# A change to a kernel

A Trainium2 kernel in raw Bass. Each change is traced through the code before it is run; then its result is given, and at the end why.

## The inputs

From the reference program:

~~~python
kernel_name = 'mk_decoder_postln_d1_seqx_r8_1fe567'
~~~

The reference program's inputs, by name, type and shape:

~~~text
x: float32 [32, 128, 128]
ctx_1024: float32 [32, 128, 128]
fside_BxS2_0: float32 [32, 128]
L0_attn_ln0_w: float32 [128]
L0_attn_ln0_b: float32 [128]
L0_attn_ln1_w: float32 [4, 128]
L0_attn_ln1_b: float32 [4, 128]
L0_attn_ln2_w: float32 [4, 128]
L0_attn_ln2_b: float32 [4, 128]
L0_attn_time_decay: float32 [4, 128]
L0_attn_time_first: float32 [4, 128]
L0_attn_tmk: float32 [4, 128]
L0_attn_tmv: float32 [4, 128]
L0_attn_tmr: float32 [4, 128]
L0_attn_Wk: float32 [4, 128, 128]
L0_attn_Wv: float32 [4, 128, 128]
L0_attn_Wr: float32 [4, 128, 128]
L0_attn_Wo: float32 [4, 128, 128]
L0_attn_cmk: float32 [4, 128]
L0_attn_cmr: float32 [4, 128]
L0_attn_Wck: float32 [4, 512, 128]
L0_attn_Wcv: float32 [4, 128, 512]
L0_attn_Wcr: float32 [4, 128, 128]
L0_xattn_Wq: float32 [128, 128]
L0_xattn_Wk: float32 [128, 128]
L0_xattn_Wv: float32 [128, 128]
L0_xattn_Wo: float32 [128, 128]
L0_ffn_router_W: float32 [2, 128, 6]
L0_ffn_router_b: float32 [2, 6]
L0_ffn_gate_bias: float32 [2, 6]
L0_ffn_exp_Wup: float32 [6, 128, 128]
L0_ffn_exp_bup: float32 [6, 128]
L0_ffn_exp_Wg: float32 [6, 128, 128]
L0_ffn_exp_bg: float32 [6, 128]
L0_ffn_exp_Wdown: float32 [6, 128, 128]
L0_ffn_exp_bdown: float32 [6, 128]
L0_ffn_share_Wup: float32 [128, 256]
L0_ffn_share_bup: float32 [256]
L0_ffn_share_Wg: float32 [128, 128]
L0_ffn_share_bg: float32 [128]
L0_ffn_share_Wdown: float32 [128, 128]
L0_ffn_share_bdown: float32 [128]
L0_ffn_norm_w: float32 [2, 128]
~~~

## The kernel

This version passes the check below. Parts that the changes do not touch are left out, as marked.

~~~python
from contextlib import ExitStack
import concourse.bass as bass
from concourse import mybir
P = 128
LAYERS = 4
ROWS = 4
N = ROWS * P
PAD = P + 1
STREAMS = 2
# ... lines 10 to 16 stand in the diff
FF = 4
EPS = 1e-5
RMS_EPS = 1e-6
FAR = -1e38
TOP = 40.0
F32 = mybir.dt.float32
# ... lines 23 to 26 left out
VEC = {name: 4 * n for n, name in enumerate(
    ["ln1_w", "ln1_b", "ln2_w", "ln2_b", "decay", "first", "tmk", "tmv", "tmr", "cmk", "cmr"])}
VEC_BUP, VEC_SBUP, VEC_BG, VEC_SBG, VEC_N = 44, 50, 52, 58, 59
# ... lines 30 to 32 left out
ROW_N = ROW_GB + ROUNDS * EXPERTS
WROWS = 2 * EXPERTS + SHARED
SIGNALS = [
# ... lines 36 to 48 stand in the diff
            return ctx.enter_context(nc.sbuf_tensor(name, shape, dt))
# ... lines 50 to 56 stand in the diff
        ROWB = sb("ROWB", [P, ROW_N])
        BDOWN = sb("BDOWN", [WROWS, P])
        CONST = sb("CONST", [P, P + 64])
        IDENT = CONST[:, 0:P]
# ... lines 61 to 67 stand in the diff
        ZTOP = sb("ZTOP", [P, LAYERS])
        WPAD = sb("WPAD", [P, LAYERS, ROWS * PAD])
        HALF = sb("HALF", [P, ROWS])
# ... lines 71 to 78 left out
        dh = per_stream("dh", [P, ROWS, P])
        mr = per_stream("mr", [P, N])
        mk = per_stream("mk", [P, N])
        mv = per_stream("mv", [P, N])
        sr = per_stream("sr", [P, N])
# ... lines 84 to 90 left out
        num = per_stream("num", [P, ROWS, P])
        kf = per_stream("kf", [P, FF, N])
        stats = per_stream("stats", [P, ROWS, 6])
        mvar = per_stream("mvar", [P, ROWS, 2])
        veps = per_stream("veps", [P, ROWS])
        rstd = per_stream("rstd", [P, ROWS])
        msq = per_stream("msq", [P, ROWS])
# ... lines 98 to 106 stand in the diff
        gt = per_stream("gt", [P, ROWS, EXPERTS])
        bi = per_stream("bi", [P, ROWS, EXPERTS])
        cmp1 = per_stream("cmp1", [P, ROWS, EXPERTS * EXPERTS])
# ... lines 110 to 113 left out
        whi = per_stream("whi", [P, ROWS, EXPERTS], F32R)
        ps = [ctx.enter_context(nc.psum_tensor(f"ps{s}", [P, 4, N], F32)) for s in range(STREAMS)]
        def inner(t):
# ... lines 117 to 125 stand in the diff
        zz = [inner(t) for t in pp]
        bhi = lo
        wT = [t[0:WROWS, :] for t in hi]
        xa = xn
# ... lines 130 to 140 stand in the diff
        setup = {n: ctx.enter_context(nc.semaphore("set_" + n)) for n in
                 ("loads", "dup_loads", "pads", "consts", "own", "half", "wx", "we")}
        w_loaded = [ctx.enter_context(nc.semaphore(f"w_loaded{l}")) for l in range(LAYERS)]
        sig = {n: [ctx.enter_context(nc.semaphore(f"{n}{s}")) for s in range(STREAMS)] for n in SIGNALS}
        dve_own = [ctx.enter_context(nc.semaphore(f"dve_own{s}")) for s in range(STREAMS)]
# ... lines 146 to 151 left out
        def load_x(sp, s, first):
            sp.dma_start(x0[s][:, :, :], xs[bass.ds(first, ROWS), :, :].rearrange("b t c -> t b c")).then_inc(
                sig["x_loaded"][s], 16)
        steps = [0, 0]
        def done(s, ins):
            ins.then_inc(dve_own[s], 1)
            steps[s] += 1
            return steps[s]
# ... lines 160 to 168 left out
        def ahead_norm(dve, s):
# ... lines 170 to 177 left out
            row = ROWB[:, ROW_LN0B:ROW_LN0B + P].unsqueeze(1).broadcast_to([P, ROWS, P])
# ... lines 179 to 184 left out
        with nc.Block() as block:
            @block.sync
            def _(sp):
                for s in range(STREAMS):
                    load_x(sp, s, s * ROWS)
# ... lines 190 to 198 stand in the diff
            def _(act):
                for l in range(LAYERS):
                    if l == 1:
                        act.wait_ge(setup["loads"], 16 * 3)
                    act.dma_start(W[:, LAYER_W * l:LAYER_W * (l + 1), :], wl[:, LAYER_W * l:LAYER_W * (l + 1), :]
                                  ).then_inc(w_loaded[l], 16)
                act.dma_start(WX[:, :, :], wx).then_inc(setup["wx"], 16)
                act.dma_start(WE[:, :, :], we).then_inc(setup["we"], 16)
                nc.scalar.activation(NEGW[:, :], VECS[:, VEC["decay"]:VEC["decay"] + LAYERS], ACT.Exp).then_inc(
                    setup["own"], 1)
            @block.vector
            def _(dve):
                nc.vector.memset(HALF[:, :], -0.5).then_inc(setup["half"], 1)
# ... lines 212 to 214 left out
                dve.wait_ge(setup["loads"], 16 * 3)
# ... lines 216 to 218 left out
                nc.vector.tensor_copy(ONES2[:, :], CONST[:, P + 38:P + 39].broadcast_to([P, P]))
                nc.vector.tensor_copy(WSEL[:, :], CONST[0:WROWS, P + 40:P + 40 + EXPERTS])
                nc.vector.tensor_scalar(ZTOP[:, :], VECS[:, VEC["first"]:VEC["first"] + LAYERS], -1.0, TOP,
                                        ALU.mult, ALU.add)
                for s in range(STREAMS):
                    nc.vector.memset(wts[s][:, :, 2 * EXPERTS:WROWS], 1.0)
                dve.wait_ge(setup["own"], 1)
                dve.wait_ge(setup["pads"], 1)
                for l in range(LAYERS):
                    nc.vector.tensor_scalar(WPAD[:, l, :], WPAD[:, l, :], NEGW[:, l:l + 1], None,
                                            ALU.subtract).then_inc(setup["consts"], 1)
# ... lines 230 to 240 stand in the diff
                pool.wait_ge(setup["half"], 1)
                for s in range(STREAMS):
                    ahead_root(pool, s, 1)
                for s in range(STREAMS):
# ... lines 245 to 253 stand in the diff
                    ahead_root(pool, s, 2)
        nc.all_engine_barrier(sems_to_clear=range(used[0].num, used[-1].num + 1))
        with nc.Fori(0, PAIRS) as pair:
            with nc.Block() as block:
                both = range(STREAMS)
                @block.sync
                def _(sp):
                    for s in both:
                        first = pair * (STREAMS * ROWS) + s * ROWS
                        sp.dma_start(ctxs[s][:, :], ctxT[:, bass.ds(first * P, N)]).then_inc(
                            sig["ctx_loaded"][s], 16)
                        sp.dma_start(kbias[s][:, :], biasT[:, bass.ds(first, ROWS)]).then_inc(
                            sig["bias_loaded"][s], 16)
                    for s in both:
                        first = pair * (STREAMS * ROWS) + s * ROWS
                        sp.wait_ge(sig["cv"][s], LAYERS)
                        sp.dma_start(brow[s][:, :], bias_rows[:, bass.ds(first * P, N)]).then_inc(
                            sig["bias_loaded"][s], 16)
                    for s in both:
                        sp.wait_ge(sig["var"][s], 2 * LAYERS)
                        load_x(sp, s, pair * (STREAMS * ROWS) + (STREAMS + s) * ROWS)
                    for s in both:
                        first = pair * (STREAMS * ROWS) + s * ROWS
                        sp.wait_ge(sig["xn"][s], 2 * LAYERS + 4)
                        sp.dma_start(out[bass.ds(first, ROWS), :, :].rearrange("b t c -> t b c"), xn[s][:, :, :]
                                     ).then_inc(sig["stored"][s], 16)
                    for s in both:
                        sp.wait_ge(sig["stored"][s], 16)
                @block.gpsimd
                def _(pool):
                    norms = 2 * LAYERS + 1 + ROUNDS + 1
                    order = []
                    for time_mix, channel_mix in slots():
                        order += [part[0] for part in (time_mix, channel_mix) if part]
                    seen = [0, 0]
                    def root(s):
                        seen[s] += 1
                        pool.wait_ge(sig["var"][s], seen[s])
                        nc.gpsimd.tensor_tensor(rstd[s][:, :], veps[s][:, :], HALF[:, :], ALU.pow).then_inc(
# ... lines 293 to 309 stand in the diff
                        if n < 2:
                            for s in both:
                                ahead_root(pool, s, n + 1)
                @block.tensor
                def _(pe):
                    def transposes(s, src, bank):
                        for b in range(ROWS):
                            last = nc.tensor.transpose(ps[s][:, bank, b * P:(b + 1) * P], src[s][:, b, :], IDENT)
                        return last
                    def token_major(s, src, w, bank, first=True, stop=True):
                        for b in range(ROWS):
                            last = nc.tensor.matmul(ps[s][:, bank, b * P:(b + 1) * P], src[:, b * P:(b + 1) * P], w,
                                                    start=first and b == 0, stop=stop, skip_group_check=True)
                        return last
                    def product(s, w, src, bank, start=True, stop=True):
                        return nc.tensor.matmul(ps[s][:, bank, :], w, src, start=start, stop=stop)
                    def features(c, m, f):
                        product(c, W[:, LAYER_W * m + WCK + f, :], mk[c][:, :], f).then_inc(sig["kf"][c], 1)
# ... lines 328 to 330 left out
                    for time_mix, channel_mix in slots():
# ... lines 332 to 341 left out
                        if time_mix:
                            pe.wait_ge(w_loaded[l], 16)
                            pe.wait_ge(sig["mixed"][s], 3 * l + 1)
                            product(s, W[:, w + WK, :], mk[s][:, :], 1).then_inc(sig["k_ready"][s], 1)
# ... lines 346 to 348 left out
                            product(s, W[:, w + WV, :], mv[s][:, :], 2).then_inc(sig["v_ready"][s], 1)
# ... lines 350 to 354 left out
                        if channel_mix:
# ... lines 356 to 359 left out
                            token_major(c, mr[c], W[:, v + WCR, :], 0).then_inc(sig["cr"][c], 1)
                            features_out(c, m, 0)
                            features_out(c, m, 1)
                        if time_mix:
                            pe.wait_ge(sig["rwkv"][s], l + 1)
                            token_major(s, num[s][:, :, :].rearrange("p b t -> p (b t)"), W[:, w + WO, :], 0).then_inc(
                                sig["wo"][s], 1)
# ... lines 367 to 380 stand in the diff
                        pe.wait_ge(sig["ctx_loaded"][s], 16)
                        product(s, WX[:, 1, :], ctxs[s][:, :], 2).then_inc(sig["kT"][s], 1)
                        token_major(s, ctxs[s], WX[:, 2, :], 3).then_inc(sig["vT"][s], 1)
                    for s in both:
                        pe.wait_ge(sig["xn"][s], 2 * LAYERS + 1)
                        transposes(s, xn, 0).then_inc(sig["xT"][s], 1)
# ... lines 387 to 411 stand in the diff
                        for g in range(4):
                            parts = slice(32 * g, 32 * g + 2)
# ... lines 414 to 420 stand in the diff
                                            IDENT).then_inc(sig["mT"][s], 1)
                    def scores_by_key(s, b):
                        pe.wait_ge(sig["mT_out"][s], b + 1)
                        for g in range(4):
                            parts = slice(32 * g, 32 * g + GROUPS)
# ... lines 426 to 443 stand in the diff
                            scores_by_query(s, b)
                        for s in both:
                            turn_maxima(s, b)
                            scores_by_key(s, b)
# ... lines 448 to 457 stand in the diff
                            if j == 0:
                                pe.wait_ge(sig["xn"][s], 2 * LAYERS + 2)
                            else:
# ... lines 461 to 477 left out
                        for s in both:
                            for b in range(ROWS):
                                last = nc.tensor.matmul(ps[s][:, 2, b * EXPERTS:(b + 1) * EXPERTS],
# ... lines 481 to 483 left out
                            last.then_inc(sig["gate"][s], 1)
                        gate(0)
                        up(1)
                        for u in range(UNITS):
                            n = UNITS * j + u
                            if u == SHARED:
                                for s in both:
                                    pe.wait_ge(sig["w_split"][s], j + 1)
                                    for b in range(ROWS):
                                        last = nc.tensor.transpose(ps[s][0:WROWS, 2, b * P:(b + 1) * P], wts[s][:, b, :],
                                                                   IDENT)
                                    last.then_inc(sig["wT"][s], 1)
# ... lines 496 to 511 left out
                        for s in both:
                            for b in range(ROWS):
                                last = nc.tensor.matmul(ps[s][:, 3, b * P:(b + 1) * P],
# ... lines 515 to 518 left out
                def _(act):
# ... lines 520 to 529 left out
                    def square(c, m, f):
                        act.wait_ge(sig["relu"][c], FF * m + f + 1)
                        nc.scalar.activation(kf[c][:, f, :], kf[c][:, f, :], ACT.Square).then_inc(
                            sig["squared"][c], 1)
                    for time_mix, channel_mix in slots():
# ... lines 535 to 540 left out
                        if time_mix:
                            act.wait_ge(sig["k_ready"][s], l + 1)
                            nc.scalar.activation(inner(kp[s]), ps[s][:, 1, :].rearrange("p (b t) -> p b t", t=P),
                                                 ACT.Identity).then_inc(sig["kp"][s], 1)
                            act.wait_ge(sig["r_ready"][s], l + 1)
                            nc.scalar.activation(sr[s][:, :], ps[s][:, 3, :], ACT.Sigmoid).then_inc(sig["sr"][s], 1)
# ... lines 547 to 549 left out
                        if time_mix:
                            nc.scalar.preload_act_table_set("natural_log_exp_and_others")
                            act.wait_ge(sig["args"][s], 3 * l + 1)
                            nc.scalar.activation(inner(cc[s]), inner(cc[s]), ACT.Exp).then_inc(sig["decays"][s], 1)
                            act.wait_ge(sig["args"][s], 3 * l + 2)
                            nc.scalar.activation(inner(aa[s]), inner(aa[s]), ACT.Exp, scale=-1.0).then_inc(
                                sig["decays"][s], 1)
                            act.wait_ge(sig["args"][s], 3 * l + 3)
                            nc.scalar.activation(zz[s], zz[s], ACT.Exp, bias=vecs("first", l)).then_inc(
# ... lines 559 to 567 left out
                        if time_mix:
                            act.wait_ge(sig["den"][s], l + 1)
                            nc.scalar.activation(den[s][:, :, :], den[s][:, :, :], ACT.Ln).then_inc(
                                sig["act_own"][s], 1)
                            act.wait_ge(sig["act_own"][s], l + 1)
                            nc.scalar.activation(den[s][:, :, :], den[s][:, :, :], ACT.Exp, scale=-1.0).then_inc(
                                sig["inv"][s], 1)
                        if channel_mix:
# ... lines 576 to 578 left out
                            nc.scalar.activation(sr[c][:, :], ps[c][:, 0, :], ACT.Sigmoid).then_inc(sig["sig"][c], 1)
                    for s in both:
# ... lines 581 to 609 stand in the diff
                        act.wait_ge(sig["bias_loaded"][s], 32)
                        if b:
                            act.wait_ge(sig["pv"][s], b)
                        nc.scalar.activation(probs[s][:, :, :].rearrange("p a b -> p (a b)"),
# ... lines 614 to 645 stand in the diff
                            nc.scalar.activation(xT[s][:, :], ps[s][:, 0, :], ACT.Identity).then_inc(sig["h"][s], 1)
                        def up_out(u):
                            n = UNITS * j + u
                            at = VEC_SBUP + u if u < SHARED else VEC_BUP + u - SHARED
                            for s in both:
# ... lines 651 to 653 left out
                                nc.scalar.activation(h_e[s][u % 2], ps[s][:, 0, :], ACT.Identity,
                                                     bias=VECS[:, at:at + 1]).then_inc(sig["h_out"][s], 1)
                        up_out(0)
                        for u in range(UNITS):
                            n = UNITS * j + u
                            at = VEC_SBG if u < SHARED else VEC_BG + u - SHARED
                            for s in both:
                                act.wait_ge(sig["g_ready"][s], n + 1)
                                nc.scalar.activation(silu_e[s][u % 2], ps[s][:, 1, :], ACT.Silu,
                                                     bias=VECS[:, at:at + 1]).then_inc(sig["silu"][s], 1)
                            if u < UNITS - 1:
                                up_out(u + 1)
                            if u == 0:
                                for s in both:
                                    act.wait_ge(sig["gate_max"][s], j + 1)
                                    nc.scalar.activation(gt[s][:, :, :], gt[s][:, :, :], ACT.Exp).then_inc(
                                        sig["gate_exp"][s], 1)
                            if u == SHARED:
                                for s in both:
                                    act.wait_ge(sig["wT"][s], j + 1)
                                    nc.scalar.activation(wT[s], ps[s][0:WROWS, 2, :], ACT.Identity).then_inc(
                                        sig["wT_out"][s], 1)
                @block.vector
                def _(dve):
# ... lines 678 to 680 left out
                    def need(s, n):
                        dve.wait_ge(dve_own[s], n)
# ... lines 683 to 698 left out
                    def normed(s, dst, src):
                        norms[s] += 1
                        dve.wait_ge(sig["rstd"][s], norms[s])
                        for b in range(ROWS):
                            last = nc.vector.tensor_scalar(dst[s][:, b, :], src[s][:, b, :], mvar[s][:, b, 0:1],
# ... lines 704 to 715 left out
                    for time_mix, channel_mix in slots():
                        if time_mix:
# ... lines 718 to 720 left out
                            else:
                                for b in range(ROWS):
                                    last = nc.vector.tensor_scalar(
# ... lines 724 to 740 left out
                        if time_mix:
# ... lines 742 to 772 left out
                            dve.wait_ge(sig["sr"][s], l + 1)
# ... lines 774 to 776 left out
                            dve.wait_ge(sig["inv"][s], l + 1)
                            need(s, n_sr)
                            nc.vector.tensor_tensor(num[s][:, :, :], num[s][:, :, :], den[s][:, :, :],
                                                    ALU.mult).then_inc(sig["rwkv"][s], 1)
                        if time_mix:
                            dve.wait_ge(sig["wo"][s], l + 1)
# ... lines 783 to 786 left out
                        if channel_mix:
# ... lines 788 to 793 left out
                            if m == LAYERS - 1:
                                need(c, done(c, nc.vector.tensor_tensor(x[c][:, :, :], x[c][:, :, :], x0[c][:, :, :],
# ... lines 796 to 799 left out
                    for s in both:
                        dve.wait_ge(sig["bias_loaded"][s], 32)
                        need(s, done(s, nc.vector.tensor_scalar(brow[s][:, :], brow[s][:, :], HEAD ** 0.5, None,
                                                                ALU.mult)))
                        need(s, done(s, nc.vector.tensor_copy(bhi[s][:, :], brow[s][:, :])))
                        need(s, done(s, nc.vector.tensor_scalar(bhi[s][:, :], bhi[s][:, :].bitcast(F32), PART, None,
# ... lines 806 to 827 stand in the diff
                                                ps[s][:, :, :].rearrange("p g (t k) -> p g t k", k=P),
                                                AX.X, ALU.max).then_inc(sig["s_max"][s], 1)
                    def maxima_to_blocks(s, b):
                        dve.wait_ge(sig["mT"][s], b + 1)
                        nc.vector.tensor_tensor(mT[s][:, :, :],
# ... lines 833 to 847 stand in the diff
                            x[s][:, :, :], xa[s][:, :, :], ps[s][:, 1, :].rearrange("p (b t) -> p b t", t=P), ALU.add)))
                        variances(s, x, EPS)
                    for s in both:
                        normed(s, xa, x).then_inc(sig["xn"][s], 1)
                    for j in range(ROUNDS):
                        rb = ROWB[:, ROW_RB + j * EXPERTS:ROW_RB + (j + 1) * EXPERTS].unsqueeze(1).broadcast_to(
                            [P, ROWS, EXPERTS])
                        gb = ROWB[:, ROW_GB + j * EXPERTS:ROW_GB + (j + 1) * EXPERTS].unsqueeze(1).broadcast_to(
                            [P, ROWS, EXPERTS])
                        for s in both:
# ... lines 858 to 884 left out
                            nc.vector.tensor_tensor(gt[s][:, :, :], gt[s][:, :, :],
                                                    gmax[s][:, :].unsqueeze(2).broadcast_to([P, ROWS, EXPERTS]),
                                                    ALU.subtract).then_inc(sig["gate_max"][s], 1)
                        for u in range(UNITS):
# ... lines 889 to 912 left out
                            if u >= SHARED:
                                for s in both:
                                    need(s, halves[s])
                                    dve.wait_ge(sig["wb"][s], EXPERTS * j + u - SHARED + 1)
                                    nc.vector.tensor_tensor(t_e[s][u % 2], t_e[s][u % 2], ps[s][:, 2, :],
                                                            ALU.mult).then_inc(sig["t_out"][s], 1)
# ... lines 919 to 934 left out
                        for s in both:
                            norms[s] += 1
                            dve.wait_ge(sig["rstd"][s], norms[s])
                            for b in range(ROWS):
                                last = nc.vector.scalar_tensor_tensor(
                                    x[s][:, b, :], x[s][:, b, :], rstd[s][:, b:b + 1],
                                    ROWB[:, ROW_NORM + j * P:ROW_NORM + (j + 1) * P], ALU.mult, ALU.mult)
                            last.then_inc(sig["x_new"][s], 1)
# ... lines 943 to 949 left out
            nc.all_engine_barrier(sems_to_clear=range(used[0].num, used[-1].num + 1))
def kernel(**inputs):
    import numpy as np
# ... lines 953 to 955 left out
    a = {k: np.asarray(v) for k, v in inputs.items()}
# ... lines 957 to 960 left out
        return [w[:, i:i + P] for i in range(0, w.shape[1], P)]
    wl = []
# ... lines 963 to 974 stand in the diff
                            "cmk", "cmr")]
    vec += [f["exp_bup"].T, f["share_bup"].reshape(SHARED, P).T, f["exp_bg"].T, f["share_bg"].reshape(1, P).T]
    rows = np.concatenate([r["ln0_w"], r["ln0_b"], f["norm_w"].ravel(), f["router_b"].ravel(), f["gate_bias"].ravel()])
    bdown = np.concatenate([f["exp_bdown"], f["exp_bdown"], np.stack([f["share_bdown"]] * SHARED)])
    const = np.zeros((P, P + 64), np.float32)
    const[:, :P] = np.eye(P)
    const[:, P:P + 36] = np.tri(EXPERTS, k=-1).reshape(1, 36)
    const[1::2, P + 36] = 1.0
    const[:, P + 38] = 1.0
    for g in range(4):
# ... lines 985 to 997 stand in the diff
        "biasT": a["fside_BxS2_0"].T,
        "bias_rows": np.broadcast_to(a["fside_BxS2_0"].reshape(1, -1), (P, a["fside_BxS2_0"].size)),
# ... lines 1000 to 1006 stand in the diff
    args = [nc.dram_tensor(n, v.shape, mb.dt.from_np(v.dtype), kind="ExternalInput").ap() for n, v in arrays.items()]
    out = nc.dram_tensor("out", a["x"].shape, F32, kind="ExternalOutput").ap()
    network(nc, *args, out)
    result = run_bass_kernel_spmd(nc, [arrays], core_ids=[0])
    return result.results[0]["out"]
~~~

## The check

Each version is built for the chip and then run in the instruction-level simulator with its race detector on. The run must end, and the outputs must be finite and agree with the reference within bounds. A version can fail by a data race, a semaphore race, a deadlock, NaN or inf, wrong values, a read of memory that it has not written, or a refusal by the build. The simulator fills memory that was never written with NaN and refuses most reads of bytes that still belong to an earlier tile.

## Change 1, to the kernel above

~~~diff
--- before.py
+++ after.py
@@ -10,7 +10,7 @@
 HEADS = 16
 HEAD = P // HEADS
 GROUPS = HEADS // 4
-DIAG = 4 * 64 + HEAD
+WIDE = HEAD + 1
 EXPERTS = 6
 SHARED = 2
 ROUNDS = 2
@@ -36,13 +36,13 @@
     "x_loaded", "ctx_loaded", "bias_loaded", "stored",
     "var", "rstd", "xn", "xT", "h", "mixed", "r_ready", "k_ready", "v_ready", "sr", "kp", "args",
     "decays", "den", "inv", "act_own", "rwkv", "wo", "mixed2", "kf", "relu", "squared", "cr", "sig", "cv", "x_new",
-    "qT", "kT", "vT", "k_kept", "high", "low", "v_kept", "windows", "dup", "dup_out", "dup_out2", "bias_split", "s_ready", "s_max",
-    "mT", "mT_out", "st_ready", "probs", "pv", "heads_out", "logs", "inverse", "divided", "attn",
+    "qT", "kT", "vT", "q_kept", "k_kept", "v_kept", "bias_split", "s_ready", "s_max",
+    "mT", "mT_out", "st_ready", "probs", "pv", "heads_out", "hT", "hT_out", "attn",
     "gate", "gate_max", "gate_exp", "w_split", "wT", "wT_out", "up", "h_out", "g_ready", "silu", "wb", "t_out",
     "z_part", "z_done",
     "next_var", "next_rstd",
 ]
-def network(nc, xs, ctxT, biasT, bias_rows, wl, wx, we, wrout, vec, rows, bdown, const, dup, out):
+def network(nc, xs, ctxT, biasT, bias_rows, wl, wx, we, wrout, vec, rows, bdown, const, out):
     PAIRS = out.shape[0] // (ROWS * STREAMS)
     with ExitStack() as ctx:
         def sb(name, shape, dt=F32):
@@ -50,7 +50,7 @@
         def per_stream(name, shape, dt=F32):
             return [sb(f"{name}{s}", shape, dt) for s in range(STREAMS)]
         W = sb("W", [P, LAYERS * LAYER_W, P])
-        WX = sb("WX", [P, 5, P])
+        WX = sb("WX", [P, 4, P])
         WE = sb("WE", [P, UNITS * 3, P])
         WROUT = sb("WROUT", [P, ROUNDS * EXPERTS])
         VECS = sb("VECS", [P, VEC_N])
@@ -61,7 +61,7 @@
         LOWER = CONST[:, P:P + EXPERTS * EXPERTS]
         PART = CONST[:, P + 36:P + 37]
         NEGEYE = CONST[:, P + 48:P + 48 + GROUPS]
-        DUP = sb("DUP", [P, 4 * GROUPS, P], F32R)
+        PLACE = CONST[:, P + 56:P + 60]
         ONES2 = sb("ONES2", [P, P], F32R)
         WSEL = sb("WSEL", [WROWS, EXPERTS], F32R)
         NEGW = sb("NEGW", [P, LAYERS])
@@ -98,9 +98,11 @@
         ctxs = per_stream("ctxs", [P, N])
         hi = per_stream("hi", [P, N], F32R)
         lo = per_stream("lo", [P, N], F32R)
-        qs = per_stream("qs", [P, GROUPS, N], F32R)
-        ks = per_stream("ks", [P, GROUPS, N], F32R)
-        vz = per_stream("vz", [P, GROUPS * DIAG])
+        qn = per_stream("qn", [P, N])
+        km = per_stream("km", [P, 4, N])
+        va = per_stream("va", [P, ROWS, HEADS, WIDE])
+        ht = per_stream("ht", [P, ROWS, P])
+        rden = per_stream("rden", [P, HEADS])
         kbias = per_stream("kbias", [P, ROWS])
         bsp = per_stream("bsp", [P, N], F32R)
         smax = per_stream("smax", [P, 4, 32])
@@ -117,9 +119,6 @@
             return t[:, :, 1:PAD]
         def before(t):
             return t[:, :, 0:P]
-        def windows(s, at):
-            v = vz[s][:, :].rearrange("p (t r) -> p t r", r=DIAG)[:, :, 0:4 * 64]
-            return v.rearrange("p t (g c) -> p t g c", c=64)[:, :, :, at:at + HEAD]
         def flat(t):
             return t[:, :, :].rearrange("p b t -> p (b t)")
         ee = den = dh
@@ -130,11 +129,9 @@
         xT = mr
         probs = kf
         x1 = [t[:, 2, :].rearrange("p (b t) -> p b t", b=ROWS) for t in kf]
-        vals = dh
         brow = [t[:, FF - 1, :] for t in kf]
         mT = [t[:, :].rearrange("p (g t) -> p g t", t=P) for t in hi]
-        heads = [[mk[s][:, :], mv[s][:, :]] for s in range(STREAMS)]
-        inv = [[sr[s][:, :], num[s][:, :, :].rearrange("p b t -> p (b t)")] for s in range(STREAMS)]
+        hT = mk
         h_e = [[mk[s][:, :], dh[s][:, :, :].rearrange("p b t -> p (b t)")] for s in range(STREAMS)]
         silu_e = [[mv[s][:, :], num[s][:, :, :].rearrange("p b t -> p (b t)")] for s in range(STREAMS)]
         t_e = [[sr[s][:, :], kf[s][:, 0, :]] for s in range(STREAMS)]
@@ -190,9 +187,6 @@
                 sp.dma_start(VECS[:, :], vec).then_inc(setup["loads"], 16)
                 sp.dma_start(ROWB[:, :], rows).then_inc(setup["loads"], 16)
                 sp.dma_start(CONST[:, :], const).then_inc(setup["loads"], 16)
-                for half in range(2):
-                    sp.dma_start(kf[half][:, 0:2, :].rearrange("p a b -> p (a b)"), dup[:, half, :]).then_inc(
-                        setup["dup_loads"], 16)
                 sp.dma_start(BDOWN[:, :], bdown).then_inc(setup["dup_loads"], 16)
                 sp.dma_start(WROUT[:, :], wrout).then_inc(setup["dup_loads"], 16)
             @block.scalar
@@ -230,11 +224,6 @@
                 dve.wait_ge(setup["consts"], LAYERS)
                 wp = WPAD[:, :, :].rearrange("p l (b t) -> p (l b) t", t=PAD)
                 nc.vector.memset(wp[:, :, 0:1], FAR)
-                dve.wait_ge(setup["dup_loads"], 16 * 4)
-                for half in range(2):
-                    nc.vector.tensor_copy(
-                        DUP[:, 2 * GROUPS * half:2 * GROUPS * (half + 1), :].rearrange("p a b -> p (a b)"),
-                        kf[half][:, 0:2, :].rearrange("p a b -> p (a b)"))
             @block.gpsimd
             def _(pool):
                 nc.gpsimd.memset(WPAD[:, :, :], 0.0).then_inc(setup["pads"], 1)
@@ -245,9 +234,7 @@
                     nc.gpsimd.memset(hp[s][:, :, 0:1], 0.0)
                     nc.gpsimd.memset(kp[s][:, :, 0:1], FAR)
                     nc.gpsimd.memset(smax[s][:, :, :], 0.0)
-                    nc.gpsimd.memset(vz[s][:, :], 0.0).then_inc(setup["pads"], 1)
-                    pool.wait_ge(setup["pads"], s + 2)
-                    nc.gpsimd.memset(windows(s, 32), 1.0)
+                    nc.gpsimd.memset(va[s][:, :, :, :], 1.0)
                     for t in (aa, cc, cv):
                         nc.gpsimd.memset(t[s][:, :, 0:1], 0.0)
                 for s in range(STREAMS):
@@ -293,17 +280,6 @@
                             sig["rstd"][s], 1)
                     for s in order:
                         root(s)
-                    for s in both:
-                        for tile in inv[s]:
-                            nc.gpsimd.memset(tile, 0.0)
-                    for b in range(ROWS):
-                        for s in both:
-                            pool.wait_ge(sig["v_kept"][s], 1)
-                            if b:
-                                pool.wait_ge(sig["pv"][s], b)
-                            nc.gpsimd.tensor_copy(windows(s, 0), vals[s][:, b, :].rearrange(
-                                "p (t g d) -> p t g d", g=4, d=HEAD)).then_inc(
-                                sig["windows"][s], 1)
                     for n in range(norms - seen[0]):
                         for s in both:
                             root(s)
@@ -367,14 +343,6 @@
                         if channel_mix:
                             features_out(c, m, 2)
                             features_out(c, m, 3).then_inc(sig["cv"][c], 1)
-                    def scores(s, rows_of, cols_of, toks):
-                        for t in range(GROUPS):
-                            for g in range(4):
-                                part = slice(32 * g, 32 * g + 32)
-                                last = nc.tensor.matmul(ps[s][:, g, t * P:(t + 1) * P], rows_of[s][part, t, toks],
-                                                        cols_of[s][part, t, toks], start=False, stop=t == GROUPS - 1,
-                                                        skip_group_check=True)
-                        return last
                     pe.wait_ge(setup["wx"], 16)
                     for s in both:
                         pe.wait_ge(sig["relu"][s], FF * LAYERS)
@@ -387,25 +355,12 @@
                     for s in both:
                         pe.wait_ge(sig["h"][s], 2 * LAYERS + 1)
                         product(s, WX[:, 0, :], xT[s][:, :], 1).then_inc(sig["qT"][s], 1)
-                    for which in range(2):
-                        for s in both:
-                            pe.wait_ge(sig["high"][s], which + 1)
-                            pe.wait_ge(sig["low"][s], which + 1)
-                            if which == 0:
-                                pe.wait_ge(sig["v_kept"][s], 1)
-                                pe.wait_ge(sig["k_kept"][s], 1)
-                            for t in range(GROUPS):
-                                if which == 1:
-                                    pe.wait_ge(sig["dup_out2" if t % 2 else "dup_out"][s], t // 2 + 1)
-                                at = 2 * GROUPS * which + t
-                                nc.tensor.matmul(ps[s][:, t, :], DUP[:, at, :], hi[s][:, :], start=True, stop=False)
-                                nc.tensor.matmul(ps[s][:, t, :], DUP[:, at + GROUPS, :], lo[s][:, :], start=False,
-                                                 stop=True).then_inc(sig["dup"][s], 1)
                     def scores_by_query(s, b):
                         toks = slice(b * P, (b + 1) * P)
                         if b == 0:
-                            pe.wait_ge(sig["dup_out"][s], GROUPS)
-                            pe.wait_ge(sig["dup_out2"][s], GROUPS)
+                            pe.wait_ge(sig["q_kept"][s], 1)
+                            pe.wait_ge(sig["k_kept"][s], 1)
+                            pe.wait_ge(sig["v_kept"][s], 1)
                             pe.wait_ge(sig["bias_split"][s], 1)
                         else:
                             pe.wait_ge(sig["heads_out"][s], b)
@@ -414,7 +369,12 @@
                             bias = bsp[s][parts, toks].unsqueeze(1).broadcast_to([2, 4, P])
                             nc.tensor.matmul(ps[s][:, g, :].rearrange("p (t k) -> p t k", t=4), ONES2[parts, :], bias,
                                              start=True, stop=False, skip_group_check=True)
-                        scores(s, qs, ks, toks).then_inc(sig["s_ready"][s], 1)
+                        for g in range(4):
+                            part = slice(32 * g, 32 * g + 32)
+                            last = nc.tensor.matmul(ps[s][:, g, :].rearrange("p (t k) -> p t k", t=4),
+                                                    qn[s][part, toks], km[s][part, :, toks], start=False, stop=True,
+                                                    skip_group_check=True)
+                        last.then_inc(sig["s_ready"][s], 1)
                     def turn_maxima(s, b):
                         pe.wait_ge(sig["s_max"][s], b + 1)
                         nc.tensor.transpose(ps[s][:, 0, 0:P], smax[s][:, :, :].rearrange("p g t -> p (g t)"),
@@ -426,18 +386,22 @@
                             nc.tensor.matmul(ps[s][:, g, :], ONES2[parts, :],
                                              mT[s][parts, :, :].rearrange("p t q -> p (t q)"),
                                              start=True, stop=False, skip_group_check=True)
-                        scores(s, ks, qs, slice(b * P, (b + 1) * P)).then_inc(sig["st_ready"][s], 1)
+                        toks = slice(b * P, (b + 1) * P)
+                        for t in range(4):
+                            for g in range(4):
+                                part = slice(32 * g, 32 * g + 32)
+                                last = nc.tensor.matmul(ps[s][:, g, t * P:(t + 1) * P], km[s][part, t, toks],
+                                                        qn[s][part, toks], start=False, stop=t == 3,
+                                                        skip_group_check=True)
+                        last.then_inc(sig["st_ready"][s], 1)
                     def weighted(s, b):
                         pe.wait_ge(sig["probs"][s], b + 1)
-                        pe.wait_ge(sig["windows"][s], b + 1)
                         for g in range(4):
-                            for t in range(GROUPS):
-                                at = 64 * (4 * t + g)
-                                half = 64 * (g % 2)
-                                last = nc.tensor.matmul(
-                                    ps[s][half:half + 64, 0, (g // 2) * P:(g // 2 + 1) * P],
-                                    vz[s][:, at:at + 64], probs[s][:, g, t * P:(t + 1) * P],
-                                    start=g < 2 and t == 0, stop=t == GROUPS - 1, skip_group_check=True)
+                            for t in range(4):
+                                h = 4 * g + t
+                                last = nc.tensor.matmul(ps[s][:, 0, WIDE * h:WIDE * (h + 1)],
+                                                        probs[s][:, g, t * P:(t + 1) * P], va[s][:, b, h, :],
+                                                        start=h == 0, stop=True, skip_group_check=True)
                         last.then_inc(sig["pv"][s], 1)
                     for b in range(ROWS):
                         for s in both:
@@ -448,10 +412,11 @@
                         for s in both:
                             weighted(s, b)
                     for s in both:
-                        pe.wait_ge(sig["divided"][s], 1)
-                        token_major(s, heads[s][0], WX[:, 3, :], 1, True, False)
-                        pe.wait_ge(sig["divided"][s], 2)
-                        token_major(s, heads[s][1], WX[:, 4, :], 1, False, True).then_inc(sig["attn"][s], 1)
+                        pe.wait_ge(sig["heads_out"][s], ROWS)
+                        transposes(s, ht, 0).then_inc(sig["hT"][s], 1)
+                    for s in both:
+                        pe.wait_ge(sig["hT_out"][s], 1)
+                        token_major(s, hT[s], WX[:, 3, :], 1).then_inc(sig["attn"][s], 1)
                     pe.wait_ge(setup["we"], 16)
                     for j in range(ROUNDS):
                         for s in both:
@@ -581,29 +546,17 @@
                         act.wait_ge(sig["xT"][s], 2 * LAYERS + 1)
                         nc.scalar.activation(xT[s][:, :], ps[s][:, 0, :], ACT.Identity).then_inc(sig["h"][s], 1)
                     for s in both:
+                        act.wait_ge(sig["kT"][s], 1)
+                        for t in range(4):
+                            last = nc.scalar.activation(km[s][:, t, :], ps[s][:, 2, :], ACT.Identity,
+                                                        scale=PLACE[:, t:t + 1])
+                        last.then_inc(sig["k_kept"][s], 1)
                         act.wait_ge(sig["vT"][s], 1)
-                        nc.scalar.activation(vals[s][:, :, :], ps[s][:, 3, :].rearrange("p (b c) -> p b c", b=ROWS),
+                        nc.scalar.activation(va[s][:, :, :, 0:HEAD].rearrange("p b h d -> p (b h) d"),
+                                             ps[s][:, 3, :].rearrange("p (h d) -> p h d", d=HEAD),
                                              ACT.Identity).then_inc(sig["v_kept"][s], 1)
-                    for which in range(2):
-                        for s in both:
-                            if which == 0:
-                                act.wait_ge(sig["qT"][s], 1)
-                            else:
-                                act.wait_ge(sig["low"][s], 1)
-                                act.wait_ge(sig["k_kept"][s], 1)
-                                act.wait_ge(sig["dup"][s], GROUPS)
-                            source = ps[s][:, 1, :] if which == 0 else mv[s][:, :]
-                            nc.scalar.activation(hi[s][:, :], source, ACT.Identity).then_inc(sig["high"][s], 1)
-                            if which == 0:
-                                act.wait_ge(sig["kT"][s], 1)
-                                nc.scalar.activation(mv[s][:, :], ps[s][:, 2, :], ACT.Identity).then_inc(
-                                    sig["k_kept"][s], 1)
-                        for s in both:
-                            dst = ks if which else qs
-                            for t in range(0, GROUPS, 2):
-                                act.wait_ge(sig["dup"][s], GROUPS * which + t + 1)
-                                nc.scalar.activation(dst[s][:, t, :], ps[s][:, t, :], ACT.Identity).then_inc(
-                                    sig["dup_out"][s], 1)
+                        act.wait_ge(sig["qT"][s], 1)
+                        nc.scalar.activation(qn[s][:, :], ps[s][:, 1, :], ACT.Identity).then_inc(sig["q_kept"][s], 1)
                     nc.scalar.preload_act_table_set("natural_log_exp_and_others")
                     def exponentials(s, b):
                         act.wait_ge(sig["st_ready"][s], b + 1)
@@ -614,32 +567,12 @@
                                              ps[s][:, :, :].rearrange("p a b -> p (a b)"), ACT.Exp,
                                              bias=kbias[s][:, b:b + 1], scale=HEAD ** -0.5).then_inc(
                             sig["probs"][s], 1)
-                    def heads_to_sbuf(s, b):
-                        act.wait_ge(sig["pv"][s], b + 1)
-                        for k in range(2):
-                            last = nc.scalar.activation(heads[s][k][:, b * P:(b + 1) * P],
-                                                        ps[s][:, 0, k * P:(k + 1) * P], ACT.Identity)
-                        last.then_inc(sig["heads_out"][s], 1)
-                    def logs(s, b):
-                        act.wait_ge(sig["heads_out"][s], b + 1)
-                        act.wait_ge(sig["windows"][s], 1)
-                        for k in range(2):
-                            for q in (0, 64):
-                                last = nc.scalar.activation(inv[s][k][q:q + 32, b * P:(b + 1) * P],
-                                                            heads[s][k][q + 32:q + 64, b * P:(b + 1) * P], ACT.Ln)
-                        last.then_inc(sig["logs"][s], 1)
                     for b in range(ROWS):
                         for s in both:
                             exponentials(s, b)
-                        for s in both:
-                            heads_to_sbuf(s, b)
-                        for s in both:
-                            logs(s, b)
-                    for s in both:
-                        act.wait_ge(sig["logs"][s], ROWS)
-                        for k in range(2):
-                            nc.scalar.activation(inv[s][k], inv[s][k], ACT.Exp, scale=-1.0).then_inc(
-                                sig["inverse"][s], 1)
+                    for s in both:
+                        act.wait_ge(sig["hT"][s], 1)
+                        nc.scalar.activation(hT[s][:, :], ps[s][:, 0, :], ACT.Identity).then_inc(sig["hT_out"][s], 1)
                     for j in range(ROUNDS):
                         for s in both:
                             act.wait_ge(sig["xT"][s], 2 * LAYERS + 2 + j)
@@ -806,22 +739,6 @@
                                                                 ALU.mult)))
                         nc.vector.tensor_tensor(bsp[s][:, :], brow[s][:, :], bhi[s][:, :].bitcast(F32),
                                                 ALU.subtract).then_inc(sig["bias_split"][s], 1)
-                    for which in range(2):
-                        for s in both:
-                            dve.wait_ge(sig["high"][s], which + 1)
-                            if which == 1:
-                                dve.wait_ge(sig["dup"][s], GROUPS)
-                            else:
-                                dve.wait_ge(sig["bias_split"][s], 1)
-                            source = ps[s][:, 1, :] if which == 0 else mv[s][:, :]
-                            nc.vector.tensor_tensor(lo[s][:, :], source, hi[s][:, :].bitcast(F32),
-                                                    ALU.subtract).then_inc(sig["low"][s], 1)
-                        for s in both:
-                            dst = ks if which else qs
-                            for t in range(1, GROUPS, 2):
-                                dve.wait_ge(sig["dup"][s], GROUPS * which + t + 1)
-                                nc.vector.tensor_copy(dst[s][:, t, :], ps[s][:, t, :]).then_inc(
-                                    sig["dup_out2"][s], 1)
                     def maxima(s, b):
                         dve.wait_ge(sig["s_ready"][s], b + 1)
                         nc.vector.tensor_reduce(smax[s][:, :, 0:GROUPS],
@@ -833,15 +750,20 @@
                                                 ps[s][:, 0, 0:P].unsqueeze(1).broadcast_to([P, GROUPS, P]),
                                                 NEGEYE.unsqueeze(2).broadcast_to([P, GROUPS, P]),
                                                 ALU.mult).then_inc(sig["mT_out"][s], 1)
+                    def heads_kept(s, b):
+                        dve.wait_ge(sig["pv"][s], b + 1)
+                        sums = ps[s][:, 0, 0:WIDE * HEADS].rearrange("p (h d) -> p h d", d=WIDE)
+                        need(s, done(s, nc.vector.reciprocal(rden[s][:, :], sums[:, :, HEAD])))
+                        nc.vector.tensor_tensor(ht[s][:, b, :].rearrange("p (h d) -> p h d", d=HEAD),
+                                                sums[:, :, 0:HEAD],
+                                                rden[s][:, :].unsqueeze(2).broadcast_to([P, HEADS, HEAD]),
+                                                ALU.mult).then_inc(sig["heads_out"][s], 1)
                     for b in range(ROWS):
                         for s in both:
                             maxima(s, b)
                             maxima_to_blocks(s, b)
-                    for s in both:
-                        for k in range(2):
-                            dve.wait_ge(sig["inverse"][s], k + 1)
-                            nc.vector.tensor_tensor(heads[s][k], heads[s][k], inv[s][k], ALU.mult).then_inc(
-                                sig["divided"][s], 1)
+                        for s in both:
+                            heads_kept(s, b)
                     for s in both:
                         dve.wait_ge(sig["attn"][s], 1)
                         need(s, done(s, nc.vector.tensor_tensor(
@@ -963,12 +885,7 @@
     for l in range(LAYERS):
         wl += [r[n][l].T for n in ("Wr", "Wk", "Wv", "Wo")] + [r["Wcr"][l].T] + chunks(r["Wck"][l].T)
         wl += [r["Wcv"][l].T[i:i + P] for i in range(0, FF * P, P)]
-    wo = np.zeros((2, P, P), np.float32)
-    for h in range(HEADS):
-        g, place = h % 4, h // 4
-        at = 64 * (g % 2) + HEAD * place
-        wo[g // 2, at:at + HEAD] = t["Wo"].T[HEAD * h:HEAD * (h + 1)]
-    wx = [t[n].T for n in ("Wq", "Wk", "Wv")] + list(wo)
+    wx = [t[n].T for n in ("Wq", "Wk", "Wv", "Wo")]
     we = chunks(f["share_Wup"]) + list(f["exp_Wup"]) + [f["share_Wg"]] * SHARED + list(f["exp_Wg"])
     we += [f["share_Wdown"]] * SHARED + list(f["exp_Wdown"])
     vec = [r[n].T for n in ("ln1_w", "ln1_b", "ln2_w", "ln2_b", "time_decay", "time_first", "tmk", "tmv", "tmr",
@@ -985,13 +902,9 @@
         const[range(32 * g, 32 * g + GROUPS), range(P + 48, P + 48 + GROUPS)] = -1.0
     for e in range(EXPERTS):
         const[[e, EXPERTS + e], P + 40 + e] = 1.0
-    dup = np.zeros((P, 2, 2, GROUPS, P), np.float32)
-    for which, highs in enumerate(((0, 2), (0, 1))):
-        for g in range(GROUPS):
-            for place in range(4):
-                for part in range(4):
-                    for d in range(HEAD):
-                        dup[HEAD * (4 * g + place) + d, which, int(part not in highs), g, 32 * place + 8 * part + d] = 1
+    for place in range(4):
+        for g in range(4):
+            const[32 * g + HEAD * place:32 * g + HEAD * (place + 1), P + 56 + place] = 1.0
     arrays = {
         "xs": np.concatenate([a["x"], a["x"][:STREAMS * ROWS]]),
         "ctxT": a["ctx_1024"].reshape(-1, P).T,
@@ -1000,7 +913,7 @@
         "wl": np.stack(wl, 1), "wx": np.stack(wx, 1), "we": np.stack(we, 1),
         "wrout": np.concatenate(list(f["router_W"]), 1),
         "vec": np.concatenate(vec, 1), "rows": np.broadcast_to(rows, (P, ROW_N)), "bdown": bdown,
-        "const": const, "dup": dup.reshape(P, 2, 2 * GROUPS * P),
+        "const": const,
     }
     nc = bacc.Bacc("TRN2", target_bir_lowering=False, num_devices=1)
     arrays = {n: np.ascontiguousarray(v) for n, v in arrays.items()}
~~~

### Trace

1. The hunks, in order.
 - Constants: `DIAG` goes and `WIDE = HEAD + 1` = 9 comes. Signals: the high/low/dup/windows/logs/inverse/divided group goes; `q_kept`, `hT`, `hT_out` come. Argument `dup` goes.
 - SBUF: `WX` goes from 5 to 4 slabs; `PLACE` is CONST columns P+56..P+59; `DUP`, `qs`, `ks`, `vz` go; `qn`, `km`, `va`, `ht`, `rden` come. `vals`, `heads`, `inv` go; `hT = mk`.
 - Setup: the two `dup` DMAs go on SP; on DVE `dve.wait_ge(setup["dup_loads"], 16 * 4)` and the DUP copies go; on Pool the vz memsets become one `va` memset.
 - Pool: the inv memsets and windows copies go.
 - PE: `scores` and the dup matmuls go; new score, `weighted` and output products, banks 0..3.
 - ACT: new evacuations to `km`, `va`, `qn`; heads, logs and inverse go; `hT` copy comes.
 - DVE: the lo/dup copies go; `heads_kept` comes.
 - Host: `wx`, `const` columns and arrays.

2. Head mapping. HEADS = 16, HEAD = 8, GROUPS = 4, so channel 8h+d sits on partition 8h+d and rows 32g..32g+31 hold heads 4g..4g+3. `const[32 * g + HEAD * place:..., P + 56 + place] = 1.0` masks place t in every group. With `scale=PLACE[:, t:t + 1]`, `km[:, t]` keeps only heads 4g+t, so a K=32 product of `qn` and `km[.., t]` is head 4g+t. In `weighted`, `h = 4 * g + t` agrees. Columns P+56..59 fit in P+64 and miss NEGEYE at P+48..51 and WSEL's at P+40..45.

3. PSUM of the scores. Does any bank receive two row tiles at once? In both score functions row tile g writes bank g only, and the bias or maxima product for bank g also uses rows starting at 32g. The `start=True` product covers all 512 columns of bank g; the K=32 products then add with `start=False`. The moving pattern [32, 4, 128] is 512 columns, the bank's limit. No two row tiles share a bank.

4. First overwrite of the four banks. For b = 0 the PE waits `q_kept`, `k_kept`, `v_kept`, `bias_split`. Bank 1 is read by the `qn` copy, bank 2 by four `km` copies with the increment on the last (ScalarE is strict FIFO), bank 3 by the `va` copy. Bank 0's ACT read was already waited on through `h` before `qT`. All four reads have ended.

5. `va`. Pool memsets all of it to 1.0 before the setup barrier; ACT rewrites `0:HEAD` only, as 64 runs of 8 (4·16 heads) from bank 3's 512 columns. Column 8 stays 1.0 and yields the denominator. The PE reads it after `v_kept`, waited on at b = 0.

6. `weighted` writes bank 0 columns 9h..9h+8, the last ending at 144. `start=h == 0` clears the bank's bits once; the others find clear bits on disjoint columns and overwrite, which is one of the two idioms in the Trainium skill's PSUM page. The output is [query, 9], with probs as stationary [key, query].

7. One trip of a row, b = 2. `scores_by_query` waits `heads_out` >= 2; DVE takes maxima at `s_ready` 3; PE transposes into bank 0 after `s_max` 3; DVE writes `mT` and increments `mT_out`; PE rescores; ACT exponentiates after `st_ready` 3 and `pv` 2; PE weights after `probs` 3; DVE `heads_kept` waits `pv` 3. DVE, ACT and PE each walk both streams in compatible order, so no cycle appears. At b = 3, `heads_out` reaches 4 = ROWS, which releases `transposes(s, ht, 0)`.

8. `heads_kept`. The reciprocal reads PSUM stride 9, writes `rden` and is waited on through `need(s, done(...))`. The next op has one PSUM input and one SBUF input, which is legal for VectorE. Next row's write to `rden` is behind a `pv` that depends on the previous `heads_out`.

9. Output product. ACT copies bank 0 to `hT` = `mk` after `hT`; PE waits `hT_out` and multiplies with `WX[:, 3]` = Wo.T into bank 1. `mk`'s earlier PE reads precede the transposes on the PE queue. The later `h_e` write to `mk` is ACT's, in `up_out`; its waits are partly left out.

10. Other removed waits. `pads` now counts one increment, the WPAD memset, and DVE waits for 1. The old `lo` wait on `bias_split` loses its purpose: `lo` is only `bhi` now. `hi` is only `mT`, then `wT`. SBUF shrinks.

11. The removed `dup_loads` wait. Before, four SP DMAs incremented it: two dup halves, `BDOWN` and `WROUT`; DVE waited for 64 in the setup block, and the all-engine barrier carried that to the PE. Now `sp.dma_start(BDOWN[:, :], bdown).then_inc(setup["dup_loads"], 16)` and the `WROUT` DMA remain, and no printed line waits on `dup_loads`. Who orders their landing before the gate and down products, which need the router weights and the bias rows?

12. The barrier? It aligns engines; the kernel itself waits on `setup["wx"]` and `setup["we"]` inside the pair loop, past the barrier, so DMAs are not taken as finished by it. A later DMA's semaphore on the SP queue, such as `ctx_loaded`? The Trainium skill's DMA page says completion is not FIFO per issuing engine.

13. A left-out line? The consuming products themselves lie in left-out lines. A hidden wait for 64 would now hang at 32. No printed line waits on `dup_loads` itself, so the `WROUT` and `BDOWN` reads may stand unordered against their DMA writes.

14. Weighing. The attention rewrite itself traces as sound in values, banks and ordering. The fault is the deleted wait, which also covered two loads that stayed. In time the loads will have long landed, so values would be right; a race detector should report the unordered DMA write and PE read. The forecast is a data race on `WROUT` or `BDOWN`.

Verdict before the run: it fails with a data race (chance of passing: 15 in 100).

### Result

The version failed with a semaphore race.

~~~text
SemaphoreRace: The program ends on core 0 but no engine of the core is ordered after these semaphore increments. Wait for each on core 0 before the program ends (a plain Pool drain also waits for Pool's own DMAs):
  semaphore $101 set_dup_loads: SP (I-57) (incremented it to 16), SP (I-58) (incremented it to 32)
~~~

## Trying a fix

Step 11 found it: `set_dup_loads` ($101), raised by SP's I-57 to 16 and I-58 to 32, lost its only wait with the DUP copies. A repair must wait for 32; DVE's setup stream does so once, before the barrier that precedes every pair.

~~~diff
--- before.py
+++ after.py
@@ -223,4 +223,5 @@
                                             ALU.subtract).then_inc(setup["consts"], 1)
                 dve.wait_ge(setup["consts"], LAYERS)
+                dve.wait_ge(setup["dup_loads"], 16 * 2)
                 wp = WPAD[:, :, :].rearrange("p l (b t) -> p (l b) t", t=PAD)
                 nc.vector.memset(wp[:, :, 0:1], FAR)
~~~

The two remaining DMAs add 16 each, so the full count is 32: the wait can neither hang nor pass before both have landed. The barrier then orders the other engines after it, which covers the loop's reads of `BDOWN` and `WROUT`. No space or new signal is needed. The remaining risk is a second fault in the rewritten attention that the first message hid; the traced banks, aliases and counts make that unlikely. Chance of passing: 88 in 100.

The patched version passed the check.

The run confirms that waiting for the full 32 is enough for this check; the patched version was not run on a chip. The patch cures the fault: both loads land before the setup barrier. Like the version before the change, it lets no engine start the first pair until both loads have landed, and it keeps the whole attention change. A later wait beside `pe.wait_ge(setup["we"], 16)` would also serve, if, as is likely, all the reads lie behind it on the PE; those lines are left out.

## Why change 1 failed

The rule comes from the message: some engine must be ordered after every DMA's semaphore increment before the program ends. Before the change, the DVE wait for 64 gave that order to all four loads, and the all-engine barrier carried it to the other engines.

Harm to a chip is unclear. The Trainium skill's DMA page gives a DMA's reader no ordering but the completion semaphore, yet the loads have likely landed long before the rounds. No run shown here reads wrong bytes.

The trace in hindsight. Steps 11 to 13 found the place: "no printed line waits on `dup_loads`". Step 14 then went wrong: "a race detector should report the unordered DMA write and PE read". It did not ask what the check makes of the increments themselves.

If no left-out line puts an engine after the increments of `dup_loads`, as the message confirms, the remaining increments are a fault whichever lines read `WROUT` and `BDOWN`. Step 14 should have put this above a data race, which also needs consumers that the printed lines do not show.

The data race that it named is not in the message. The numbers that decide the case, 64 before and 32 after in steps 11 and 13, recount correctly.

To carry over. When a change deletes the consumer of some loads together with its wait, list every DMA that still increments that semaphore. A DMA increment that no engine is ordered after when the program ends fails this check as a semaphore race, whatever happens to the data.
